# A change to a kernel

A Trainium2 kernel in Tile for eight cores. Each change is traced through the code before it is run; then its result is given, and at the end why.

## The inputs

From the reference program:

~~~python
kernel_name = 'mk_recurrent_d1_jaxref_r4_8a3611'
~~~

The reference program's inputs, by name, type and shape, before any split over the cores:

~~~text
L0_attn_x: bfloat16 [1, 4096, 256]
L0_attn_time_decay: bfloat16 [256]
L0_attn_time_first: bfloat16 [256]
L0_attn_time_mix_k: bfloat16 [1, 1, 256]
L0_attn_time_mix_v: bfloat16 [1, 1, 256]
L0_attn_time_mix_r: bfloat16 [1, 1, 256]
L0_attn_Wk: bfloat16 [256, 256]
L0_attn_Wv: bfloat16 [256, 256]
L0_attn_Wr: bfloat16 [256, 256]
L0_attn_Wo: bfloat16 [256, 256]
L0_ffn_cn_w1: bfloat16 [256, 256]
L0_ffn_cn_b1: bfloat16 [256]
L0_ffn_cn_w2: bfloat16 [256, 128]
L0_ffn_cn_b2: bfloat16 [128]
L0_ffn_cn_w3: bfloat16 [128, 64]
L0_ffn_cn_b3: bfloat16 [64]
L0_ffn_cn_w4: bfloat16 [64, 1]
L0_ffn_cn_b4: bfloat16 [1]
L0_ffn_gc_w1: bfloat16 [256, 128]
L0_ffn_gc_b1: bfloat16 [128]
L0_ffn_gc_w2: bfloat16 [128, 64]
L0_ffn_gc_b2: bfloat16 [64]
L0_ffn_gc_w3: bfloat16 [64, 1]
L0_ffn_gc_b3: bfloat16 [1]
L0_ffn_adaptive_range: bfloat16 [1]
~~~

## The kernel

This version passes the check below.

~~~python
import numpy as np
import ml_dtypes
from concourse import mybir
import concourse.bass as bass
from concourse.masks import make_identity
from concourse.libnrt import PhysicalAddress, get_dma_mask_from_physical, logical_to_physical_core_id
A = mybir.AluOpType
F = mybir.ActivationFunctionType
AX = mybir.AxisListType.X
f32 = mybir.dt.float32
bf = mybir.dt.bfloat16
LNEXP_SET = "natural_log_exp_and_others"
GELU_SET = "gelu_and_others"
EXP_SET = "exp_and_others"
def input_shard_spec():
    return {"L0_attn_x": (None, ("core_a", "core_b", "hbm"), None)}
def _rank_table():
    t = np.zeros((8, 128, 32), np.float32)
    for r in range(8):
        e = np.zeros((8, 2), np.float32)
        if r:
            e[r - 1] = 1.0
        t[r, :, 0:16] = e.reshape(-1)
        for j in range(8):
            t[r, :, 16 + j] = 512.0 * (r - 1 - j) if j < r else 0.0
            t[r, :, 24 + j] = 0.0 if j < r else 1e38
    return t
def _ramp_rows():
    n = 511 - np.arange(512)
    r = np.zeros((4, 512), np.float32)
    r[0::2] = 256 * (n // 256)
    r[1::2] = n % 256
    return r
def kernel(tc, ins, outs):
    nc = tc.nc
    with nc.allow_low_precision(reason="bf16 intermediates of a bf16 kernel"), tc.manual_schedule():
        _body(tc, nc, ins, outs[0])
def _body(tc, nc, ins, out):
    V, S, T, G, Y = nc.vector, nc.scalar, nc.tensor, nc.gpsimd, nc.sync
    I = {k.replace("L0_attn_", "").replace("L0_ffn_", ""): v[(slice(None),) * len(v.shape)] for k, v in ins.items()}
    RG = [list(range(8))]
    with tc.sbuf_pool(name="s", bufs=1) as P, \
            tc.psum_pool(name="pk", bufs=2) as PK, \
            tc.psum_pool(name="pr", bufs=1) as PR, \
            tc.psum_pool(name="ph", bufs=1) as PH, \
            tc.psum_pool(name="pm", bufs=3) as PM:
        def sb(name, shape, dt=bf):
            return P.tile(shape, dt, name=name)
        def mm(name, shape, dt=f32):
            return PM.tile(shape, dt, name=name, tag="mm")
        dump = PR.tile([128, 512], f32, name="dump")
        def warm(n):
            for _ in range(n):
                T.matmul(dump[:, 0:128], lhsT=ident[:], rhs=ident[:], start=True, stop=True)
        xt = sb("xt", [128, 4, 256])
        xv = I["x"][0].rearrange("(n p) c -> p n c", p=128)
        Y.dma_start(out=xt[:, 0:2], in_=xv[:, 0:2])
        Y.dma_start(out=xt[:, 2:4], in_=xv[:, 2:4])
        W = {}
        def loadw(n):
            W[n] = sb("w_" + n, [128, 2, 256])
            Y.dma_start(out=W[n][:], in_=I[n].rearrange("(c p) d -> p c d", p=128))
        stA = sb("stA", [10, 128])
        stB = sb("stB", [6, 128])
        def loadrow(q, t_, row, n):
            a = I[n]
            a = a[0, 0] if len(a.shape) == 3 else a
            q.dma_start(out=t_[row:row + 2, :], in_=a.rearrange("(c p) -> c p", p=128))
        loadrow(Y, stA, 4, "time_mix_k")
        loadw("Wk")
        loadrow(Y, stA, 6, "time_mix_v")
        loadrow(Y, stA, 8, "time_mix_r")
        loadw("Wv")
        loadw("cn_w1")
        loadw("Wr")
        loadw("Wo")
        gw1 = sb("gw1", [128, 2, 128])
        Y.dma_start(out=gw1[:], in_=I["gc_w1"].rearrange("(c p) d -> p c d", p=128))
        w2 = sb("w2", [128, 2, 128])
        Y.dma_start(out=w2[:], in_=I["cn_w2"].rearrange("(c p) d -> p c d", p=128))
        w3 = sb("w3", [128, 64])
        Y.dma_start(out=w3[:], in_=I["cn_w3"])
        gw2 = sb("gw2", [128, 64])
        Y.dma_start(out=gw2[:], in_=I["gc_w2"])
        b1r = sb("b1r", [2, 128])
        Y.dma_start(out=b1r[:], in_=I["cn_b1"].rearrange("(c p) -> c p", p=128))
        brow = sb("brow", [1, 4])
        S.preload_act_table_set(LNEXP_SET)
        V.memset(stB[:], 0.0)
        eps = sb("eps", [128, 1], f32)
        V.memset(eps[:], 1e-5)
        ones = sb("ones", [128, 256])
        V.memset(ones[:], 1.0)
        sgn = sb("sgn", [128, 2], f32)
        V.memset(sgn[0:64, 0:1], -1.0)
        V.memset(sgn[64:128, 0:1], 1.0)
        V.memset(sgn[0:64, 1:2], 1.0)
        V.memset(sgn[64:128, 1:2], -1.0)
        ident = sb("ident", [128, 128])
        make_identity(nc, ident[:])
        warm(30)
        loadrow(G, stA, 0, "time_decay")
        loadrow(G, stA, 2, "time_first")
        pid = G.partition_id()
        tab = sb("tab", [128, 32], f32)
        tdram = nc.inline_tensor(_rank_table(), "rank_table")
        G.dma_start(out=tab[:], in_=tdram[bass.ds(pid, 1)].rearrange("o p k -> (o p) k"))
        rrow = sb("rrow", [4, 512])
        rdram = nc.inline_tensor(_ramp_rows().astype(ml_dtypes.bfloat16), "ramp_rows")
        G.dma_start(out=rrow[:], in_=rdram[:, :])
        ind = sb("ind", [2, 512])
        G.memset(ind[:], 1.0)
        G.affine_select(out=ind[:], in_=ind[:], compare_op=A.is_ge, fill=0.0, base=0, pattern=[[1, 512]], channel_multiplier=-256)
        G.affine_select(out=ind[:], in_=ind[:], compare_op=A.is_ge, fill=0.0, base=255, pattern=[[-1, 512]], channel_multiplier=256)
        st = sb("st", [128, 4, 6], f32)
        mv = sb("mv", [128, 4, 2], f32)
        lnv = sb("lnv", [128, 4], f32)
        rstd = sb("rstd", [128, 4], f32)
        xn = sb("xn", [128, 4, 256])
        xT = sb("xT", [128, 2, 514])
        zero = sb("zero", [128, 1], f32)
        V.memset(zero[:], 0.0)
        def stats(h):
            for i in (2 * h, 2 * h + 1):
                V.bn_stats(st[:, i], xt[:, i])
            for i in (2 * h, 2 * h + 1):
                V.bn_aggr(mv[:, i], st[:, i])
            hs = slice(2 * h, 2 * h + 2)
            S.activation(lnv[:, hs], mv[:, hs, 1], F.Ln, bias=eps[:])
            S.activation(rstd[:, hs], lnv[:, hs], F.Exp, scale=-0.5)
        def norm_tile(i):
            V.tensor_scalar(xn[:, i], xt[:, i], mv[:, i, 0:1], rstd[:, i:i + 1], A.subtract, A.mult)
            tp = mm(f"tp{i}", [128, 2, 128], bf)
            for c in range(2):
                T.transpose(tp[:, c], xn[:, i, c * 128:(c + 1) * 128], ident[:])
            return tp
        def evac(i, tp):
            V.tensor_copy(xT[:, :, 2 + i * 128:130 + i * 128], tp[:])
        WA, WB = {}, {}
        col = sb("col", [128, 10], f32)
        om = sb("om", [128, 6], f32)
        def wtrans(n, c):
            tp = mm(f"t{n}{c}", [128, 256], bf)
            for d in range(2):
                T.transpose(tp[:, d * 128:(d + 1) * 128], W[n][:, d, c * 128:(c + 1) * 128], ident[:])
            return tp
        def wevac(q, n, c, tp):
            if c == 0:
                WA[n] = sb("A" + n, [128, 2, 256])
                WB[n] = sb("B" + n, [128, 2, 256])
            S.activation(WA[n][:, c], tp[:], F.Copy, scale=col[:, 4 + 2 * q + c:5 + 2 * q + c])
            S.activation(WB[n][:, c], tp[:], F.Copy, scale=om[:, 2 * q + c:2 * q + c + 1])
        small = dump[:, 128:256]
        stats(0)
        stats(1)
        T.matmul(dump[:, 128:138], lhsT=stA[:], rhs=ident[0:10, 0:10], start=True, stop=True)
        wk0 = wtrans("Wk", 0)
        t0 = norm_tile(0)
        t1 = norm_tile(1)
        V.tensor_copy(col[:], dump[:, 128:138])
        V.tensor_scalar(om[:], col[:, 4:10], -1.0, 1.0, A.mult, A.add)
        evac(0, t0)
        warm(3)
        t2 = norm_tile(2)
        evac(1, t1)
        ew0 = sb("ew0", [128, 2], f32)
        S.activation(ew0[:], col[:, 0:2], F.Exp)
        wevac(0, "Wk", 0, wk0)
        wk1 = wtrans("Wk", 1)
        warm(3)
        t3 = norm_tile(3)
        evac(2, t2)
        warm(3)
        wevac(0, "Wk", 1, wk1)
        evac(3, t3)
        mine1 = sb("mine1", [128, 2], f32)
        V.tensor_copy(mine1[:], xT[:, :, 513])
        ev1 = sb("ev1", [128, 8, 2], f32)
        wn0 = sb("wn0", [128, 2], f32)
        G.tensor_scalar(wn0[:], ew0[:], -1.0, None, A.mult)
        w4c = sb("w4c", [128, 2, 4])
        wb = wn0[:].unsqueeze(2).to_broadcast([128, 2, 2])
        G.tensor_copy(w4c[:, :, 0:2], wb)
        G.tensor_tensor(w4c[:, :, 2:4], wb, w4c[:, :, 0:2], A.subtract)
        w4p = mm("w4p", [4, 2, 128], bf)
        w4r = sb("w4r", [4, 2, 128])
        for c in range(2):
            T.transpose(w4p[:, c], w4c[:, c], ident[:])
        S.activation(w4r[:], w4p[:], F.Copy)
        with tc.collective(replica_groups=RG, shared_outs=[ev1[:]], sems=1) as cc:
            inc = cc.remote_dma_broadcast_einops(ev1[:], mine1[:], remote_sem=cc.sems[0], repeat="R p f -> S p R f")
            cc.wait_inc(cc.sems[0], inc, acquire=[ev1[:]])
        wn = sb("wn", [128, 2], f32)
        G.tensor_tensor(wn[:], w4c[:, :, 0], w4c[:, :, 2], A.add)
        for n, w, row in (("cn_b2", 128, 0), ("gc_b1", 128, 1), ("cn_b3", 64, 2), ("gc_b2", 64, 3)):
            G.dma_start(out=stB[row:row + 1, 0:w], in_=I[n].unsqueeze(0))
        for n, row in (("cn_w4", 4), ("gc_w3", 5)):
            G.dma_start(out=stB[row:row + 1, 0:64], in_=I[n].rearrange("p o -> o p"))
        for i, n in enumerate(("cn_b4", "gc_b3", "adaptive_range")):
            G.dma_start(out=brow[:, i:i + 1], in_=I[n].unsqueeze(0))
        k = [PK.tile([128, 512], f32, name=f"k{c}", tag="k") for c in range(2)]
        def proj(dst, n, c, ramp=False):
            cs_ = slice(c * 128, (c + 1) * 128)
            for i in range(2):
                T.matmul(dst, lhsT=WA[n][:, i, cs_], rhs=xT[:, i, 2:514], start=(i == 0), stop=False, skip_group_check=True)
            if ramp:
                T.matmul(dst, lhsT=w4r[:, c], rhs=rrow[:], start=False, stop=False, skip_group_check=True)
                for i in range(2):
                    T.matmul(dst[:, 1:512], lhsT=WB[n][:, i, cs_], rhs=xT[:, i, 2:513], start=False, stop=False, skip_group_check=True)
            else:
                for i in range(2):
                    T.matmul(dst, lhsT=WB[n][:, i, cs_], rhs=xT[:, i, 1:513], start=False, stop=(i == 1), skip_group_check=True)
        for c in range(2):
            proj(k[c][:], "Wk", c, ramp=True)
        pr1 = sb("pr1", [128, 8, 2], f32)
        V.tensor_tensor(pr1[:], ev1[:], tab[:, 0:16].rearrange("p (j f) -> p j f", j=8), A.mult)
        V.tensor_reduce(xT[:, :, 1], pr1[:].rearrange("p j f -> p f j"), AX, A.add)
        for c in range(2):
            for i in range(2):
                T.matmul(k[c][:, 0:1], lhsT=WB["Wk"][:, i, c * 128:(c + 1) * 128], rhs=xT[:, i, 1:2], start=False, stop=(i == 1), skip_group_check=True)
        wv0 = wtrans("Wv", 0)
        wv1 = wtrans("Wv", 1)
        wevac(1, "Wv", 0, wv0)
        wevac(1, "Wv", 1, wv1)
        S.preload_act_table_set(EXP_SET)
        M = sb("M", [128, 2, 513], f32)
        mine2 = sb("mine2", [128, 8], f32)
        we = sb("we", [128, 2, 512])
        v = sb("v", [128, 2, 512])
        junk = sb("junk", [128, 512])
        V.memset(M[:, :, 0], -1e38)
        w1 = W["cn_w1"]
        w1t = sb("w1t", [128, 2, 256])
        V.tensor_scalar(w1t[:, 0], w1[:, 1], sgn[:, 0:1], None, A.mult)
        V.tensor_scalar(w1t[:, 1], w1[:, 0], sgn[:, 1:2], None, A.mult)
        for c in range(2):
            V.tensor_tensor_scan(M[:, c, 1:513], zero[:].to_broadcast([128, 512]), k[c][:], -1e38, A.add, A.max)
            V.tensor_scalar(mine2[:, 3 * c:3 * c + 1], M[:, c, 512:513], -1.0, None, A.mult)
        vps = []
        for c in range(2):
            vp = mm(f"v{c}", [128, 512])
            proj(vp[:], "Wv", c)
            vps.append(vp)
        for c in range(2):
            for i in range(4):
                T.matmul(dump[:, 140 + c:141 + c], lhsT=xn[:, i, c * 128:(c + 1) * 128], rhs=ones[:, 0:1], start=(i == 0), stop=(i == 3))
        for c in range(2):
            S.activation(we[:, c], k[c][:], F.Exp, bias=mine2[:, 3 * c:3 * c + 1], accum_out=mine2[:, 3 * c + 2:3 * c + 3])
            S.activation(v[:, c], vps[c][:], F.Copy)
        V.tensor_copy(mine2[:, 6:8], dump[:, 140:142])
        ew = sb("ew", [128, 2], f32)
        V.tensor_scalar(ew[:], wn[:], -1.0, None, A.mult)
        sgb = sb("sgb", [128, 2], f32)
        V.tensor_tensor(sgb[:], wn[:], col[:, 2:4], A.add)
        WD = sb("WD", [128, 2, 8], f32)
        for c in range(2):
            V.scalar_tensor_tensor(WD[:, c], tab[:, 16:24], ew[:, c:c + 1], tab[:, 24:32], A.mult, A.add)
        V.tensor_scalar(sgb[:], sgb[:], -0.5, None, A.mult)
        for c in range(2):
            V.tensor_tensor_reduce(junk[:], we[:, c], v[:, c], 1.0, 0.0, A.mult, A.add, accum_out=mine2[:, 3 * c + 1:3 * c + 2])
        ev2 = sb("ev2", [128, 8, 8], f32)
        with tc.collective(replica_groups=RG, shared_outs=[ev2[:]], sems=1) as cc:
            inc = cc.remote_dma_broadcast_einops(ev2[:], mine2[:], remote_sem=cc.sems[0], repeat="R p f -> S p R f")
            cc.wait_inc(cc.sems[0], inc, acquire=[ev2[:]])
        X12 = sb("X12", [128, 4, 512])
        def x12(i, eng):
            xp = mm(f"x12{i}", [128, 512])
            for o, wm in ((0, w1), (256, w1t)):
                for c in range(2):
                    T.matmul(xp[:, o:o + 256], lhsT=xT[:, c, 2 + i * 128:130 + i * 128], rhs=wm[:, c], start=(c == 0), stop=(c == 1))
            if eng is S:
                S.activation(X12[:, i], xp[:], F.Copy)
            else:
                V.tensor_copy(X12[:, i], xp[:])
        wr0 = wtrans("Wr", 0)
        wevac(2, "Wr", 0, wr0)
        x12(0, V)
        x12(1, V)
        wr1 = wtrans("Wr", 1)
        wevac(2, "Wr", 1, wr1)
        T.matmul(dump[:, 144:150], lhsT=stB[:], rhs=ident[0:6, 0:6], start=True, stop=True)
        T.matmul(dump[:, 150:153], lhsT=ones[0:1, 0:128], rhs=brow[0:1, 0:3], start=True, stop=True)
        cb = sb("cb", [128, 4], f32)
        V.tensor_copy(cb[:], dump[:, 144:148])
        w4b = sb("w4b", [128, 2])
        V.tensor_copy(w4b[:], dump[:, 148:150])
        sc = sb("sc", [128, 4], f32)
        V.tensor_scalar(sc[:, 0:2], dump[:, 150:152], 0.5, None, A.mult)
        V.tensor_scalar(sc[:, 2:3], dump[:, 152:153], 0.3, None, A.mult)
        V.tensor_scalar(sc[:, 3:4], dump[:, 152:153], 0.7, None, A.mult)
        arI = sb("arI", [128, 128])
        V.tensor_scalar(arI[:], ident[:], sc[:, 2:3], None, A.mult)
        h1 = [PH.tile([128, 2, 256], f32, name=f"h1{h}") for h in range(2)]
        for h in range(2):
            T.matmul(h1[h][:].rearrange("p a b -> p (a b)"), lhsT=b1r[:], rhs=ind[:], start=True, stop=False, skip_group_check=True)
            for o in range(2):
                for c in range(2):
                    T.matmul(h1[h][:, o], lhsT=w1[:, c, o * 128:(o + 1) * 128], rhs=xT[:, c, 2 + h * 256:258 + h * 256], start=False, stop=False, skip_group_check=True)
        x12(2, S)
        e4 = ev2[:, :, 0:6].rearrange("p j (c s) -> p c s j", c=2)
        NL = sb("NL", [128, 2, 8], f32)
        V.tensor_tensor(NL[:], e4[:, :, 0], WD[:], A.add)
        nO = sb("nO", [128, 2], f32)
        V.tensor_reduce(nO[:], NL[:], AX, A.min)
        wt = sb("wt", [128, 2, 8], f32)
        V.tensor_tensor(wt[:], NL[:], nO[:].unsqueeze(2).to_broadcast([128, 2, 8]), A.subtract)
        Cc = sb("Cc", [128, 2], f32)
        V.scalar_tensor_tensor(Cc[:], ew[:], -512.0, nO[:], A.mult, A.subtract)
        S.activation(wt[:], wt[:], F.Exp, scale=-1.0)
        e = sb("e", [128, 2, 512], f32)
        ea = sb("ea", [128, 2, 512], f32)
        eb = sb("eb", [128, 2, 512], f32)
        A2 = sb("A2", [128, 2, 512], f32)
        B2 = sb("B2", [128, 2, 512])
        thr = sb("thr", [128, 2, 512])
        th = sb("th", [128, 2, 512], f32)
        sg = sb("sg", [128, 2, 512])
        sr = sb("sr", [128, 2, 512])
        def rproj(c):
            rp = mm(f"r{c}", [128, 512])
            proj(rp[:], "Wr", c)
            S.activation(thr[:, c], rp[:], F.Tanh, scale=0.5)
        rproj(0)
        for c in range(2):
            V.scalar_tensor_tensor(e[:, c], M[:, c, 0:512], Cc[:, c:c + 1], k[c][:], A.max, A.subtract)
            V.tensor_scalar(ea[:, c], e[:, c], 0.0, None, A.min)
            G.tensor_tensor(eb[:, c], e[:, c], ea[:, c], A.subtract)
            S.activation(A2[:, c], ea[:, c], F.Exp)
            if c == 0:
                PQ = sb("PQ", [128, 2, 2], f32)
                pq8 = sb("pq8", [128, 2, 2, 8], f32)
                for s_ in range(2):
                    V.tensor_tensor(pq8[:, :, s_], e4[:, :, 1 + s_], wt[:], A.mult)
                V.tensor_reduce(PQ[:], pq8[:], AX, A.add)
        S.activation(B2[:, 0], eb[:, 0], F.Exp, scale=-1.0)
        S.activation(B2[:, 1], eb[:, 1], F.Exp, scale=-1.0)
        S.preload_act_table_set(GELU_SET)
        pS = sb("pS", [128, 2, 513])
        qS = sb("qS", [128, 2, 513])
        gm = sb("gm", [128, 2])
        gms = sb("gms", [128, 2], f32)
        V.tensor_reduce(gms[:], ev2[:, :, 6:8].rearrange("p j f -> p f j"), AX, A.add)
        V.tensor_copy(pS[:, :, 0], PQ[:, :, 0])
        V.tensor_copy(qS[:, :, 0], PQ[:, :, 1])
        V.tensor_scalar(gm[:], gms[:], 1.0 / 4096, None, A.mult)
        x12(3, V)
        bv = sb("bv", [128, 2, 512])
        def scan(dst, c, data, init):
            V.tensor_tensor_scan(dst[:, c, 1:513], A2[:, c], data[:, c], init, A.mult, A.add)
        tw = sb("tw", [128, 4, 256])
        cs = sb("cs", [128, 3, 4], f32)
        cd = sb("cd", [128, 4], f32)
        negc = sb("negc", [128, 4], f32)
        g1 = sb("g1", [128, 2, 2, 256])
        g2 = sb("g2", [128, 2, 256])
        g3 = sb("g3", [64, 2, 256])
        t4 = sb("t4", [128, 3, 4], f32)
        dg1 = sb("dg1", [128, 4, 128])
        dg2 = sb("dg2", [128, 2, 4, 128])
        dg3 = sb("dg3", [128, 2, 4, 128])
        uu = sb("uu", [128, 4, 4], f32)
        ab3 = sb("ab3", [128, 2, 4], f32)
        tm = sb("tm", [128, 2, 4], f32)
        base = sb("base", [128, 1], f32)
        baseI = sb("baseI", [128, 128])
        num = sb("num", [128, 2, 512])
        den = sb("den", [128, 2, 512])
        qm = sb("qm", [128, 2, 512])
        gh1 = sb("gh1", [128, 1])
        gh2 = sb("gh2", [64, 1])
        thg = sb("thg", [128, 1], f32)
        def cyc_a(cy, h):
            if cy:
                for j in range(2):
                    t_ = 2 * h + j
                    for o in range(2):
                        osl = slice(o * 128, (o + 1) * 128)
                        x2s = slice(256 + o * 128, 256 + (o + 1) * 128)
                        dst = h1[h][:, o, j * 128:(j + 1) * 128]
                        if cy == 1:
                            T.matmul(dst, lhsT=X12[:, t_, x2s], rhs=dg1[:, t_], start=False, stop=False, skip_group_check=True)
                        else:
                            T.matmul(dst, lhsT=X12[:, t_, x2s], rhs=dg2[:, 1, t_], start=False, stop=False, skip_group_check=True)
                            T.matmul(dst, lhsT=X12[:, t_, osl], rhs=dg2[:, 0, t_], start=False, stop=True, skip_group_check=True)
            S.activation(g1[:, h], h1[h][:], F.Gelu)
        def cyc_b(cy, h):
            hp = mm(f"h2{cy}{h}", [128, 256])
            for c in range(2):
                T.matmul(hp[:], lhsT=w2[:, c], rhs=g1[:, h, c], start=(c == 0), stop=(c == 1))
            warm(4)
            S.activation(g2[:, h], hp[:], F.Gelu, bias=cb[:, 0:1])
        def cyc_c(cy, h):
            hp = mm(f"h3{cy}{h}", [64, 256])
            T.matmul(hp[:], lhsT=w3[:], rhs=g2[:, h], start=True, stop=True)
            warm(4)
            S.activation(g3[:, h], hp[:], F.Gelu, bias=cb[0:64, 2:3])
        def cyc_d(cy, h):
            c0 = 160 + 8 * h
            for j in range(2):
                T.matmul(dump[:, c0 + j:c0 + j + 1], lhsT=g3[:, h, j * 128:(j + 1) * 128], rhs=w4b[0:64, 0:1], start=True, stop=True)
            warm(4)
            hs = slice(2 * h, 2 * h + 2)
            S.activation(t4[:, cy, hs], dump[:, c0:c0 + 2], F.Tanh, scale=0.5, bias=sc[:, 0:1])
        def cyc_e(cy, h):
            hs = slice(2 * h, 2 * h + 2)
            if cy == 0:
                for t_ in (2 * h, 2 * h + 1):
                    V.scalar_tensor_tensor(dg1[:, t_], arI[:], t4[:, 0, t_:t_ + 1], baseI[:], A.mult, A.add)
                G.tensor_scalar(cs[:, 0, hs], t4[:, 0, hs], sc[:, 2:3], base[:, 0:1], A.mult, A.add)
                G.tensor_scalar(negc[:, hs], cs[:, 0, hs], -1.0, None, A.mult)
            elif cy == 1:
                for t_ in (2 * h, 2 * h + 1):
                    V.scalar_tensor_tensor(dg2[:, 1, t_], arI[:], t4[:, 1, t_:t_ + 1], baseI[:], A.mult, A.add)
                    V.tensor_scalar(dg2[:, 0, t_], dg2[:, 1, t_], negc[:, t_:t_ + 1], None, A.mult)
                G.tensor_scalar(cs[:, 1, hs], t4[:, 1, hs], sc[:, 2:3], base[:, 0:1], A.mult, A.add)
                G.tensor_tensor(cd[:, hs], negc[:, hs], cs[:, 1, hs], A.mult)
                G.tensor_scalar(uu[:, 0, hs], cd[:, hs], 1.0, None, A.add)
                G.tensor_tensor(uu[:, 1, hs], cs[:, 0, hs], cs[:, 1, hs], A.add)
                G.tensor_tensor(uu[:, 2, hs], negc[:, hs], cs[:, 1, hs], A.subtract)
            else:
                V.tensor_scalar(cs[:, 2, hs], t4[:, 2, hs], sc[:, 2:3], base[:, 0:1], A.mult, A.add)
                V.tensor_tensor(tm[:, 0, hs], cs[:, 2, hs], uu[:, 2, hs], A.mult)
                V.tensor_tensor(tm[:, 1, hs], cs[:, 2, hs], uu[:, 0, hs], A.mult)
                V.tensor_tensor(ab3[:, :, hs], tm[:, :, hs], uu[:, 0:2, hs], A.add)
                for t_ in (2 * h, 2 * h + 1):
                    for s_ in range(2):
                        V.tensor_scalar(dg3[:, s_, t_], ident[:], ab3[:, s_, t_:t_ + 1], None, A.mult)
        def sigma(c):
            S.activation(th[:, c], e[:, c], F.Tanh, scale=0.5, bias=sgb[:, c:c + 1])
            G.tensor_scalar(sg[:, c], th[:, c], 0.5, 0.5, A.mult, A.add)
        def denom(c):
            V.tensor_scalar(qm[:, c], qS[:, c, 0:512], 1.0, None, A.subtract)
            V.tensor_tensor(den[:, c], qm[:, c], sg[:, c], A.mult)
        def numer(c):
            V.tensor_tensor(num[:, c], pS[:, c, 0:512], v[:, c], A.subtract)
            V.tensor_tensor(num[:, c], num[:, c], sg[:, c], A.mult)
            V.tensor_tensor(num[:, c], num[:, c], v[:, c], A.add)
            G.tensor_tensor(num[:, c], num[:, c], sr[:, c], A.mult)
        def twist(dst, src, sg_):
            G.tensor_scalar(tw[:, :, dst:dst + 64], xn[:, :, src:src + 64], sg_, None, A.mult)
        V.tensor_tensor(bv[:, 0], B2[:, 0], v[:, 0], A.mult)
        scan(qS, 0, B2, PQ[:, 0, 1:2])
        scan(pS, 0, bv, PQ[:, 0, 0:1])
        V.tensor_tensor(bv[:, 1], B2[:, 1], v[:, 1], A.mult)
        for c in range(2):
            T.matmul(dump[:, 154:155], lhsT=gw1[:, c], rhs=gm[:, c:c + 1], start=(c == 0), stop=(c == 1))
        cyc_a(0, 0)
        S.activation(gh1[:], dump[:, 154:155], F.Gelu, bias=cb[:, 1:2])
        T.matmul(dump[0:64, 155:156], lhsT=gw2[:], rhs=gh1[:], start=True, stop=True)
        cyc_a(0, 1)
        S.activation(gh2[:], dump[0:64, 155:156], F.Gelu, bias=cb[0:64, 3:4])
        T.matmul(dump[:, 156:157], lhsT=w4b[0:64, 1:2].to_broadcast([64, 128]), rhs=gh2[:], start=True, stop=True)
        rproj(1)
        cyc_b(0, 0)
        S.activation(thg[:], dump[:, 156:157], F.Tanh, scale=0.5, bias=sc[:, 1:2])
        G.tensor_scalar(base[:], thg[:], sc[:, 3:4], 0.1, A.mult, A.add)
        for c in range(2):
            G.tensor_scalar(sr[:, c], thr[:, c], 0.5, 0.5, A.mult, A.add)
        cyc_b(0, 1)
        cyc_c(0, 0)
        sigma(0)
        cyc_c(0, 1)
        V.tensor_scalar(baseI[:], ident[:], base[:, 0:1], None, A.mult)
        cyc_d(0, 0)
        sigma(1)
        cyc_d(0, 1)
        scan(qS, 1, B2, PQ[:, 1, 1:2])
        cyc_e(0, 0)
        cyc_a(1, 0)
        cyc_e(0, 1)
        scan(pS, 1, bv, PQ[:, 1, 0:1])
        WoT = sb("WoT", [128, 2, 256])
        tp = mm("tWo", [128, 2, 256], bf)
        for c in range(2):
            for d in range(2):
                T.transpose(tp[:, c, d * 128:(d + 1) * 128], W["Wo"][:, d, c * 128:(c + 1) * 128], ident[:])
        S.activation(WoT[:], tp[:], F.Copy, scale=0.5)
        cyc_a(1, 1)
        cyc_b(1, 0)
        cyc_b(1, 1)
        denom(0)
        numer(0)
        cyc_c(1, 0)
        cyc_c(1, 1)
        cyc_d(1, 0)
        cyc_d(1, 1)
        cyc_e(1, 0)
        cyc_a(2, 0)
        cyc_e(1, 1)
        for a_ in ((0, 128, 1.0), (64, 192, -1.0), (128, 0, -1.0), (192, 64, 1.0)):
            twist(*a_)
        denom(1)
        cyc_a(2, 1)
        cyc_b(2, 0)
        cyc_b(2, 1)
        numer(1)
        cyc_c(2, 0)
        cyc_c(2, 1)
        cyc_d(2, 0)
        cyc_d(2, 1)
        tz = sb("tz", [128, 2, 512])
        zps = []
        for h in range(2):
            cyc_e(2, h)
            zp = mm(f"z{h}", [128, 2, 256])
            for j in range(2):
                T.matmul(zp[:, j], lhsT=dg3[:, 0, 2 * h + j], rhs=xn[:, 2 * h + j], start=True, stop=False)
                T.matmul(zp[:, j], lhsT=dg3[:, 1, 2 * h + j], rhs=tw[:, 2 * h + j], start=False, stop=True)
            S.activation(tz[:, h], zp[:].rearrange("p a b -> p (a b)"), F.Tanh, scale=0.5)
            zps.append(zp)
        gz = sb("gz", [128, 2, 512])
        for h in range(2):
            V.scalar_tensor_tensor(gz[:, h], tz[:, h], 1.0, zps[h][:].rearrange("p a b -> p (a b)"), A.add, A.mult)
        ld = sb("ld", [128, 2, 512], f32)
        rd = sb("rd", [128, 2, 512])
        rw = sb("rw", [128, 2, 512])
        ot = [sb(f"ot{i}", [128, 256]) for i in range(4)]
        sgt = sb("sgt", [128, 4, 256])
        S.preload_act_table_set(LNEXP_SET)
        for h in range(2):
            ts_ = slice(h * 256, h * 256 + 256)
            S.activation(ld[:, :, ts_], den[:, :, ts_], F.Ln, bias=1.0)
            S.activation(rd[:, :, ts_], ld[:, :, ts_], F.Exp, scale=-1.0)
        for h in range(2):
            ts_ = slice(h * 256, h * 256 + 256)
            V.tensor_tensor(rw[:, :, ts_], num[:, :, ts_], rd[:, :, ts_], A.mult)
            warm(8)
            for i in (2 * h, 2 * h + 1):
                sp = mm(f"sp{i}", [128, 256])
                for c in range(2):
                    T.matmul(sp[:], lhsT=rw[:, c, i * 128:(i + 1) * 128], rhs=WoT[:, c], start=(c == 0), stop=(c == 1))
                V.tensor_tensor(sgt[:, i], sp[:], gz[:, h, (i % 2) * 256:(i % 2 + 1) * 256], A.mult)
                V.tensor_tensor(ot[i][:], sgt[:, i], xt[:, i], A.add)
        rc = [sb(f"rc{i}", [128, 7, 256]) for i in range(4)]
        ov = out[0].rearrange("(r n p) c -> n p r c", r=8, p=128)
        with tc.collective(replica_groups=RG, shared_outs=[r_[:] for r_ in rc], sems=4) as cc:
            for arm in tc.SwitchCoreId([mybir.EngineType.Pool, mybir.EngineType.SP], n=512):
                r = arm.logical % 8
                first = arm.logical - r
                par = arm.node_id_4 & 1
                dst = logical_to_physical_core_id(first, par, trn_type="TRN2")
                if r == 0:
                    tot = sum(bin(get_dma_mask_from_physical(logical_to_physical_core_id(first + q, par, trn_type="TRN2"), dst)).count("1") for q in range(1, 8))
                    cc.wait_entry_barrier(synchronizes=[r_[:] for r_ in rc])
                    for i in range(4):
                        Y.dma_start(out=ov[i][:, 0], in_=ot[i][:])
                        cc.wait_inc(cc.sems[i], tot, acquire=[rc[i][:]])
                        Y.dma_start(out=ov[i][:, 1:8], in_=rc[i][:])
                else:
                    pa = PhysicalAddress.from_phys(dst, node_id=arm.node_id_4)
                    mask = get_dma_mask_from_physical(int(arm) % 128, dst)
                    for i in range(4):
                        cc.remote_dma(rc[i][:, r - 1], ot[i][:], remote_sem=cc.sems[i], pid=pa.pnc, routing_id=pa.rid, dma_engine_mask=mask)
~~~

## The check

Each version is built for the chip and then run in the instruction-level simulator with its race detector on. The run must end, and the outputs must be finite and agree with the reference within bounds. A version can fail by a data race, a semaphore race, a deadlock, NaN or inf, wrong values, a read of memory that it has not written, or a refusal by the build. The simulator fills memory that was never written with NaN and refuses most reads of bytes that still belong to an earlier tile. Tile gives a tile its slot at its first write; tiles of one tag take their slots in the order in which the code first writes them, while other ready work may be reordered; a deadlock over slots is found when the kernel is built.

## Change 1, to the kernel above

~~~diff
--- before.py
+++ after.py
@@ -48,7 +48,9 @@
             return P.tile(shape, dt, name=name)
         def mm(name, shape, dt=f32):
             return PM.tile(shape, dt, name=name, tag="mm")
-        dump = PR.tile([128, 512], f32, name="dump")
+        dump = PR.tile([128, 128], f32, name="dump", tag="tiny")
+        def tiny(name, shape):
+            return PR.tile(shape, f32, name=name, tag="tiny")
         def warm(n):
             for _ in range(n):
                 T.matmul(dump[:, 0:128], lhsT=ident[:], rhs=ident[:], start=True, stop=True)
@@ -150,14 +152,14 @@
                 WB[n] = sb("B" + n, [128, 2, 256])
             S.activation(WA[n][:, c], tp[:], F.Copy, scale=col[:, 4 + 2 * q + c:5 + 2 * q + c])
             S.activation(WB[n][:, c], tp[:], F.Copy, scale=om[:, 2 * q + c:2 * q + c + 1])
-        small = dump[:, 128:256]
         stats(0)
         stats(1)
-        T.matmul(dump[:, 128:138], lhsT=stA[:], rhs=ident[0:10, 0:10], start=True, stop=True)
+        colp = mm("colp", [128, 10])
+        T.matmul(colp[:], lhsT=stA[:], rhs=ident[0:10, 0:10], start=True, stop=True)
         wk0 = wtrans("Wk", 0)
         t0 = norm_tile(0)
         t1 = norm_tile(1)
-        V.tensor_copy(col[:], dump[:, 128:138])
+        V.tensor_copy(col[:], colp[:])
         V.tensor_scalar(om[:], col[:, 4:10], -1.0, 1.0, A.mult, A.add)
         evac(0, t0)
         warm(3)
@@ -210,58 +212,17 @@
             else:
                 for i in range(2):
                     T.matmul(dst, lhsT=WB[n][:, i, cs_], rhs=xT[:, i, 1:513], start=False, stop=(i == 1), skip_group_check=True)
-        for c in range(2):
-            proj(k[c][:], "Wk", c, ramp=True)
-        pr1 = sb("pr1", [128, 8, 2], f32)
-        V.tensor_tensor(pr1[:], ev1[:], tab[:, 0:16].rearrange("p (j f) -> p j f", j=8), A.mult)
-        V.tensor_reduce(xT[:, :, 1], pr1[:].rearrange("p j f -> p f j"), AX, A.add)
-        for c in range(2):
-            for i in range(2):
-                T.matmul(k[c][:, 0:1], lhsT=WB["Wk"][:, i, c * 128:(c + 1) * 128], rhs=xT[:, i, 1:2], start=False, stop=(i == 1), skip_group_check=True)
         wv0 = wtrans("Wv", 0)
+        proj(k[0][:], "Wk", 0, ramp=True)
         wv1 = wtrans("Wv", 1)
         wevac(1, "Wv", 0, wv0)
+        proj(k[1][:], "Wk", 1, ramp=True)
         wevac(1, "Wv", 1, wv1)
         S.preload_act_table_set(EXP_SET)
-        M = sb("M", [128, 2, 513], f32)
-        mine2 = sb("mine2", [128, 8], f32)
-        we = sb("we", [128, 2, 512])
-        v = sb("v", [128, 2, 512])
-        junk = sb("junk", [128, 512])
-        V.memset(M[:, :, 0], -1e38)
         w1 = W["cn_w1"]
         w1t = sb("w1t", [128, 2, 256])
         V.tensor_scalar(w1t[:, 0], w1[:, 1], sgn[:, 0:1], None, A.mult)
         V.tensor_scalar(w1t[:, 1], w1[:, 0], sgn[:, 1:2], None, A.mult)
-        for c in range(2):
-            V.tensor_tensor_scan(M[:, c, 1:513], zero[:].to_broadcast([128, 512]), k[c][:], -1e38, A.add, A.max)
-            V.tensor_scalar(mine2[:, 3 * c:3 * c + 1], M[:, c, 512:513], -1.0, None, A.mult)
-        vps = []
-        for c in range(2):
-            vp = mm(f"v{c}", [128, 512])
-            proj(vp[:], "Wv", c)
-            vps.append(vp)
-        for c in range(2):
-            for i in range(4):
-                T.matmul(dump[:, 140 + c:141 + c], lhsT=xn[:, i, c * 128:(c + 1) * 128], rhs=ones[:, 0:1], start=(i == 0), stop=(i == 3))
-        for c in range(2):
-            S.activation(we[:, c], k[c][:], F.Exp, bias=mine2[:, 3 * c:3 * c + 1], accum_out=mine2[:, 3 * c + 2:3 * c + 3])
-            S.activation(v[:, c], vps[c][:], F.Copy)
-        V.tensor_copy(mine2[:, 6:8], dump[:, 140:142])
-        ew = sb("ew", [128, 2], f32)
-        V.tensor_scalar(ew[:], wn[:], -1.0, None, A.mult)
-        sgb = sb("sgb", [128, 2], f32)
-        V.tensor_tensor(sgb[:], wn[:], col[:, 2:4], A.add)
-        WD = sb("WD", [128, 2, 8], f32)
-        for c in range(2):
-            V.scalar_tensor_tensor(WD[:, c], tab[:, 16:24], ew[:, c:c + 1], tab[:, 24:32], A.mult, A.add)
-        V.tensor_scalar(sgb[:], sgb[:], -0.5, None, A.mult)
-        for c in range(2):
-            V.tensor_tensor_reduce(junk[:], we[:, c], v[:, c], 1.0, 0.0, A.mult, A.add, accum_out=mine2[:, 3 * c + 1:3 * c + 2])
-        ev2 = sb("ev2", [128, 8, 8], f32)
-        with tc.collective(replica_groups=RG, shared_outs=[ev2[:]], sems=1) as cc:
-            inc = cc.remote_dma_broadcast_einops(ev2[:], mine2[:], remote_sem=cc.sems[0], repeat="R p f -> S p R f")
-            cc.wait_inc(cc.sems[0], inc, acquire=[ev2[:]])
         X12 = sb("X12", [128, 4, 512])
         def x12(i, eng):
             xp = mm(f"x12{i}", [128, 512])
@@ -272,31 +233,80 @@
                 S.activation(X12[:, i], xp[:], F.Copy)
             else:
                 V.tensor_copy(X12[:, i], xp[:])
+        pr1 = sb("pr1", [128, 8, 2], f32)
+        V.tensor_tensor(pr1[:], ev1[:], tab[:, 0:16].rearrange("p (j f) -> p j f", j=8), A.mult)
+        V.tensor_reduce(xT[:, :, 1], pr1[:].rearrange("p j f -> p f j"), AX, A.add)
+        for c in range(2):
+            for i in range(2):
+                T.matmul(k[c][:, 0:1], lhsT=WB["Wk"][:, i, c * 128:(c + 1) * 128], rhs=xT[:, i, 1:2], start=False, stop=(i == 1), skip_group_check=True)
+        M = sb("M", [128, 2, 513], f32)
+        mine2 = sb("mine2", [128, 8], f32)
+        we = sb("we", [128, 2, 512])
+        v = sb("v", [128, 2, 512])
+        junk = sb("junk", [128, 512])
+        V.memset(M[:, :, 0], -1e38)
+        for c in range(2):
+            V.tensor_tensor_scan(M[:, c, 1:513], zero[:].to_broadcast([128, 512]), k[c][:], -1e38, A.add, A.max)
+            V.tensor_scalar(mine2[:, 3 * c:3 * c + 1], M[:, c, 512:513], -1.0, None, A.mult)
+        smp = tiny("smp", [128, 2])
+        x12(0, S)
+        x12(1, S)
+        vps = []
+        for c in range(2):
+            vp = mm(f"v{c}", [128, 512])
+            proj(vp[:], "Wv", c)
+            vps.append(vp)
+            S.activation(we[:, c], k[c][:], F.Exp, bias=mine2[:, 3 * c:3 * c + 1], accum_out=mine2[:, 3 * c + 2:3 * c + 3])
+            S.activation(v[:, c], vp[:], F.Copy)
+        for c in range(2):
+            for i in range(4):
+                T.matmul(smp[:, c:c + 1], lhsT=xn[:, i, c * 128:(c + 1) * 128], rhs=ones[:, 0:1], start=(i == 0), stop=(i == 3))
+        V.tensor_copy(mine2[:, 6:8], smp[:])
+        ew = sb("ew", [128, 2], f32)
+        V.tensor_scalar(ew[:], wn[:], -1.0, None, A.mult)
+        sgb = sb("sgb", [128, 2], f32)
+        V.tensor_tensor(sgb[:], wn[:], col[:, 2:4], A.add)
+        WD = sb("WD", [128, 2, 8], f32)
+        for c in range(2):
+            V.scalar_tensor_tensor(WD[:, c], tab[:, 16:24], ew[:, c:c + 1], tab[:, 24:32], A.mult, A.add)
+        V.tensor_scalar(sgb[:], sgb[:], -0.5, None, A.mult)
+        for c in range(2):
+            V.tensor_tensor_reduce(junk[:], we[:, c], v[:, c], 1.0, 0.0, A.mult, A.add, accum_out=mine2[:, 3 * c + 1:3 * c + 2])
+        ev2 = sb("ev2", [128, 8, 8], f32)
+        with tc.collective(replica_groups=RG, shared_outs=[ev2[:]], sems=1) as cc:
+            inc = cc.remote_dma_broadcast_einops(ev2[:], mine2[:], remote_sem=cc.sems[0], repeat="R p f -> S p R f")
+            cc.wait_inc(cc.sems[0], inc, acquire=[ev2[:]])
         wr0 = wtrans("Wr", 0)
+        wr1 = wtrans("Wr", 1)
         wevac(2, "Wr", 0, wr0)
-        x12(0, V)
-        x12(1, V)
-        wr1 = wtrans("Wr", 1)
         wevac(2, "Wr", 1, wr1)
-        T.matmul(dump[:, 144:150], lhsT=stB[:], rhs=ident[0:6, 0:6], start=True, stop=True)
-        T.matmul(dump[:, 150:153], lhsT=ones[0:1, 0:128], rhs=brow[0:1, 0:3], start=True, stop=True)
+        cbp = tiny("cbp", [128, 9])
+        T.matmul(cbp[:, 0:6], lhsT=stB[:], rhs=ident[0:6, 0:6], start=True, stop=True)
+        T.matmul(cbp[:, 6:9], lhsT=ones[0:1, 0:128], rhs=brow[0:1, 0:3], start=True, stop=True)
+        x12(2, V)
         cb = sb("cb", [128, 4], f32)
-        V.tensor_copy(cb[:], dump[:, 144:148])
+        V.tensor_copy(cb[:], cbp[:, 0:4])
         w4b = sb("w4b", [128, 2])
-        V.tensor_copy(w4b[:], dump[:, 148:150])
+        V.tensor_copy(w4b[:], cbp[:, 4:6])
         sc = sb("sc", [128, 4], f32)
-        V.tensor_scalar(sc[:, 0:2], dump[:, 150:152], 0.5, None, A.mult)
-        V.tensor_scalar(sc[:, 2:3], dump[:, 152:153], 0.3, None, A.mult)
-        V.tensor_scalar(sc[:, 3:4], dump[:, 152:153], 0.7, None, A.mult)
+        V.tensor_scalar(sc[:, 0:2], cbp[:, 6:8], 0.5, None, A.mult)
+        V.tensor_scalar(sc[:, 2:3], cbp[:, 8:9], 0.3, None, A.mult)
+        V.tensor_scalar(sc[:, 3:4], cbp[:, 8:9], 0.7, None, A.mult)
         arI = sb("arI", [128, 128])
         V.tensor_scalar(arI[:], ident[:], sc[:, 2:3], None, A.mult)
         h1 = [PH.tile([128, 2, 256], f32, name=f"h1{h}") for h in range(2)]
-        for h in range(2):
+        def h1_init(h):
             T.matmul(h1[h][:].rearrange("p a b -> p (a b)"), lhsT=b1r[:], rhs=ind[:], start=True, stop=False, skip_group_check=True)
             for o in range(2):
                 for c in range(2):
                     T.matmul(h1[h][:, o], lhsT=w1[:, c, o * 128:(o + 1) * 128], rhs=xT[:, c, 2 + h * 256:258 + h * 256], start=False, stop=False, skip_group_check=True)
-        x12(2, S)
+        thr = sb("thr", [128, 2, 512])
+        rps = []
+        for c in range(2):
+            rp = mm(f"r{c}", [128, 512])
+            proj(rp[:], "Wr", c)
+            rps.append(rp)
+        S.activation(thr[:, 0], rps[0][:], F.Tanh, scale=0.5)
         e4 = ev2[:, :, 0:6].rearrange("p j (c s) -> p c s j", c=2)
         NL = sb("NL", [128, 2, 8], f32)
         V.tensor_tensor(NL[:], e4[:, :, 0], WD[:], A.add)
@@ -312,28 +322,29 @@
         eb = sb("eb", [128, 2, 512], f32)
         A2 = sb("A2", [128, 2, 512], f32)
         B2 = sb("B2", [128, 2, 512])
-        thr = sb("thr", [128, 2, 512])
         th = sb("th", [128, 2, 512], f32)
         sg = sb("sg", [128, 2, 512])
         sr = sb("sr", [128, 2, 512])
-        def rproj(c):
-            rp = mm(f"r{c}", [128, 512])
-            proj(rp[:], "Wr", c)
-            S.activation(thr[:, c], rp[:], F.Tanh, scale=0.5)
-        rproj(0)
+        S.activation(thr[:, 1], rps[1][:], F.Tanh, scale=0.5)
+        h1_init(0)
+        h1_init(1)
+        WoT = sb("WoT", [128, 2, 256])
+        tp = mm("tWo", [128, 2, 256], bf)
+        for c in range(2):
+            for d in range(2):
+                T.transpose(tp[:, c, d * 128:(d + 1) * 128], W["Wo"][:, d, c * 128:(c + 1) * 128], ident[:])
         for c in range(2):
             V.scalar_tensor_tensor(e[:, c], M[:, c, 0:512], Cc[:, c:c + 1], k[c][:], A.max, A.subtract)
             V.tensor_scalar(ea[:, c], e[:, c], 0.0, None, A.min)
-            G.tensor_tensor(eb[:, c], e[:, c], ea[:, c], A.subtract)
+            V.tensor_scalar(eb[:, c], e[:, c], 0.0, None, A.max)
             S.activation(A2[:, c], ea[:, c], F.Exp)
+            S.activation(B2[:, c], eb[:, c], F.Exp, scale=-1.0)
             if c == 0:
                 PQ = sb("PQ", [128, 2, 2], f32)
                 pq8 = sb("pq8", [128, 2, 2, 8], f32)
                 for s_ in range(2):
                     V.tensor_tensor(pq8[:, :, s_], e4[:, :, 1 + s_], wt[:], A.mult)
                 V.tensor_reduce(PQ[:], pq8[:], AX, A.add)
-        S.activation(B2[:, 0], eb[:, 0], F.Exp, scale=-1.0)
-        S.activation(B2[:, 1], eb[:, 1], F.Exp, scale=-1.0)
         S.preload_act_table_set(GELU_SET)
         pS = sb("pS", [128, 2, 513])
         qS = sb("qS", [128, 2, 513])
@@ -343,7 +354,6 @@
         V.tensor_copy(pS[:, :, 0], PQ[:, :, 0])
         V.tensor_copy(qS[:, :, 0], PQ[:, :, 1])
         V.tensor_scalar(gm[:], gms[:], 1.0 / 4096, None, A.mult)
-        x12(3, V)
         bv = sb("bv", [128, 2, 512])
         def scan(dst, c, data, init):
             V.tensor_tensor_scan(dst[:, c, 1:513], A2[:, c], data[:, c], init, A.mult, A.add)
@@ -357,10 +367,7 @@
         t4 = sb("t4", [128, 3, 4], f32)
         dg1 = sb("dg1", [128, 4, 128])
         dg2 = sb("dg2", [128, 2, 4, 128])
-        dg3 = sb("dg3", [128, 2, 4, 128])
         uu = sb("uu", [128, 4, 4], f32)
-        ab3 = sb("ab3", [128, 2, 4], f32)
-        tm = sb("tm", [128, 2, 4], f32)
         base = sb("base", [128, 1], f32)
         baseI = sb("baseI", [128, 128])
         num = sb("num", [128, 2, 512])
@@ -387,20 +394,17 @@
             hp = mm(f"h2{cy}{h}", [128, 256])
             for c in range(2):
                 T.matmul(hp[:], lhsT=w2[:, c], rhs=g1[:, h, c], start=(c == 0), stop=(c == 1))
-            warm(4)
             S.activation(g2[:, h], hp[:], F.Gelu, bias=cb[:, 0:1])
         def cyc_c(cy, h):
             hp = mm(f"h3{cy}{h}", [64, 256])
             T.matmul(hp[:], lhsT=w3[:], rhs=g2[:, h], start=True, stop=True)
-            warm(4)
             S.activation(g3[:, h], hp[:], F.Gelu, bias=cb[0:64, 2:3])
         def cyc_d(cy, h):
-            c0 = 160 + 8 * h
+            h4p = mm(f"h4{cy}{h}", [128, 2])
             for j in range(2):
-                T.matmul(dump[:, c0 + j:c0 + j + 1], lhsT=g3[:, h, j * 128:(j + 1) * 128], rhs=w4b[0:64, 0:1], start=True, stop=True)
-            warm(4)
+                T.matmul(h4p[:, j:j + 1], lhsT=g3[:, h, j * 128:(j + 1) * 128], rhs=w4b[0:64, 0:1], start=True, stop=True)
             hs = slice(2 * h, 2 * h + 2)
-            S.activation(t4[:, cy, hs], dump[:, c0:c0 + 2], F.Tanh, scale=0.5, bias=sc[:, 0:1])
+            S.activation(t4[:, cy, hs], h4p[:], F.Tanh, scale=0.5, bias=sc[:, 0:1])
         def cyc_e(cy, h):
             hs = slice(2 * h, 2 * h + 2)
             if cy == 0:
@@ -416,15 +420,22 @@
                 G.tensor_tensor(cd[:, hs], negc[:, hs], cs[:, 1, hs], A.mult)
                 G.tensor_scalar(uu[:, 0, hs], cd[:, hs], 1.0, None, A.add)
                 G.tensor_tensor(uu[:, 1, hs], cs[:, 0, hs], cs[:, 1, hs], A.add)
-                G.tensor_tensor(uu[:, 2, hs], negc[:, hs], cs[:, 1, hs], A.subtract)
             else:
                 V.tensor_scalar(cs[:, 2, hs], t4[:, 2, hs], sc[:, 2:3], base[:, 0:1], A.mult, A.add)
-                V.tensor_tensor(tm[:, 0, hs], cs[:, 2, hs], uu[:, 2, hs], A.mult)
-                V.tensor_tensor(tm[:, 1, hs], cs[:, 2, hs], uu[:, 0, hs], A.mult)
-                V.tensor_tensor(ab3[:, :, hs], tm[:, :, hs], uu[:, 0:2, hs], A.add)
                 for t_ in (2 * h, 2 * h + 1):
-                    for s_ in range(2):
-                        V.tensor_scalar(dg3[:, s_, t_], ident[:], ab3[:, s_, t_:t_ + 1], None, A.mult)
+                    V.scalar_tensor_tensor(z[:, t_], tw3[:, t_], cs[:, 2, t_:t_ + 1], o3[:, t_], A.mult, A.add)
+        z = sb("z", [128, 4, 256])
+        o3 = sb("o3", [128, 4, 256])
+        tw3 = sb("tw3", [128, 4, 256])
+        o3a = sb("o3a", [128, 256])
+        QUARTERS = ((0, 128, 1.0), (64, 192, -1.0), (128, 0, -1.0), (192, 64, 1.0))
+        def out3(h):
+            hs = slice(2 * h, 2 * h + 2)
+            for t_ in (2 * h, 2 * h + 1):
+                V.tensor_scalar(o3a[:], xn[:, t_], uu[:, 0, t_:t_ + 1], None, A.mult)
+                V.scalar_tensor_tensor(o3[:, t_], tw[:, t_], uu[:, 1, t_:t_ + 1], o3a[:], A.mult, A.add)
+            for dst, src, sg_ in QUARTERS:
+                G.tensor_scalar(tw3[:, hs, dst:dst + 64], o3[:, hs, src:src + 64], sg_, None, A.mult)
         def sigma(c):
             S.activation(th[:, c], e[:, c], F.Tanh, scale=0.5, bias=sgb[:, c:c + 1])
             G.tensor_scalar(sg[:, c], th[:, c], 0.5, 0.5, A.mult, A.add)
@@ -438,79 +449,73 @@
             G.tensor_tensor(num[:, c], num[:, c], sr[:, c], A.mult)
         def twist(dst, src, sg_):
             G.tensor_scalar(tw[:, :, dst:dst + 64], xn[:, :, src:src + 64], sg_, None, A.mult)
+        for a_ in QUARTERS:
+            twist(*a_)
         V.tensor_tensor(bv[:, 0], B2[:, 0], v[:, 0], A.mult)
         scan(qS, 0, B2, PQ[:, 0, 1:2])
         scan(pS, 0, bv, PQ[:, 0, 0:1])
         V.tensor_tensor(bv[:, 1], B2[:, 1], v[:, 1], A.mult)
-        for c in range(2):
-            T.matmul(dump[:, 154:155], lhsT=gw1[:, c], rhs=gm[:, c:c + 1], start=(c == 0), stop=(c == 1))
+        gcp0 = tiny("gcp0", [128, 1])
+        for c in range(2):
+            T.matmul(gcp0[:], lhsT=gw1[:, c], rhs=gm[:, c:c + 1], start=(c == 0), stop=(c == 1))
+        S.activation(gh1[:], gcp0[:], F.Gelu, bias=cb[:, 1:2])
         cyc_a(0, 0)
-        S.activation(gh1[:], dump[:, 154:155], F.Gelu, bias=cb[:, 1:2])
-        T.matmul(dump[0:64, 155:156], lhsT=gw2[:], rhs=gh1[:], start=True, stop=True)
+        gcp1 = tiny("gcp1", [64, 1])
+        T.matmul(gcp1[:], lhsT=gw2[:], rhs=gh1[:], start=True, stop=True)
+        S.activation(gh2[:], gcp1[:], F.Gelu, bias=cb[0:64, 3:4])
         cyc_a(0, 1)
-        S.activation(gh2[:], dump[0:64, 155:156], F.Gelu, bias=cb[0:64, 3:4])
-        T.matmul(dump[:, 156:157], lhsT=w4b[0:64, 1:2].to_broadcast([64, 128]), rhs=gh2[:], start=True, stop=True)
-        rproj(1)
         cyc_b(0, 0)
-        S.activation(thg[:], dump[:, 156:157], F.Tanh, scale=0.5, bias=sc[:, 1:2])
+        gcp2 = tiny("gcp2", [128, 1])
+        T.matmul(gcp2[:], lhsT=w4b[0:64, 1:2].to_broadcast([64, 128]), rhs=gh2[:], start=True, stop=True)
+        S.activation(thg[:], gcp2[:], F.Tanh, scale=0.5, bias=sc[:, 1:2])
         G.tensor_scalar(base[:], thg[:], sc[:, 3:4], 0.1, A.mult, A.add)
+        cyc_b(0, 1)
+        scan(qS, 1, B2, PQ[:, 1, 1:2])
+        V.tensor_scalar(baseI[:], ident[:], base[:, 0:1], None, A.mult)
         for c in range(2):
             G.tensor_scalar(sr[:, c], thr[:, c], 0.5, 0.5, A.mult, A.add)
-        cyc_b(0, 1)
         cyc_c(0, 0)
+        cyc_c(0, 1)
+        x12(3, S)
+        cyc_d(0, 0)
+        cyc_d(0, 1)
+        scan(pS, 1, bv, PQ[:, 1, 0:1])
+        cyc_e(0, 0)
+        cyc_e(0, 1)
         sigma(0)
-        cyc_c(0, 1)
-        V.tensor_scalar(baseI[:], ident[:], base[:, 0:1], None, A.mult)
-        cyc_d(0, 0)
+        cyc_a(1, 0)
         sigma(1)
-        cyc_d(0, 1)
-        scan(qS, 1, B2, PQ[:, 1, 1:2])
-        cyc_e(0, 0)
-        cyc_a(1, 0)
-        cyc_e(0, 1)
-        scan(pS, 1, bv, PQ[:, 1, 0:1])
-        WoT = sb("WoT", [128, 2, 256])
-        tp = mm("tWo", [128, 2, 256], bf)
-        for c in range(2):
-            for d in range(2):
-                T.transpose(tp[:, c, d * 128:(d + 1) * 128], W["Wo"][:, d, c * 128:(c + 1) * 128], ident[:])
-        S.activation(WoT[:], tp[:], F.Copy, scale=0.5)
         cyc_a(1, 1)
         cyc_b(1, 0)
         cyc_b(1, 1)
+        S.activation(WoT[:], tp[:], F.Copy, scale=0.5)
+        numer(0)
         denom(0)
-        numer(0)
         cyc_c(1, 0)
         cyc_c(1, 1)
         cyc_d(1, 0)
         cyc_d(1, 1)
         cyc_e(1, 0)
-        cyc_a(2, 0)
         cyc_e(1, 1)
-        for a_ in ((0, 128, 1.0), (64, 192, -1.0), (128, 0, -1.0), (192, 64, 1.0)):
-            twist(*a_)
+        for h in range(2):
+            cyc_a(2, h)
+        for h in range(2):
+            cyc_b(2, h)
+        out3(0)
+        numer(1)
         denom(1)
-        cyc_a(2, 1)
-        cyc_b(2, 0)
-        cyc_b(2, 1)
-        numer(1)
-        cyc_c(2, 0)
-        cyc_c(2, 1)
-        cyc_d(2, 0)
-        cyc_d(2, 1)
+        out3(1)
+        for h in range(2):
+            cyc_c(2, h)
+        for h in range(2):
+            cyc_d(2, h)
         tz = sb("tz", [128, 2, 512])
-        zps = []
+        gz = sb("gz", [128, 2, 512])
         for h in range(2):
             cyc_e(2, h)
-            zp = mm(f"z{h}", [128, 2, 256])
-            for j in range(2):
-                T.matmul(zp[:, j], lhsT=dg3[:, 0, 2 * h + j], rhs=xn[:, 2 * h + j], start=True, stop=False)
-                T.matmul(zp[:, j], lhsT=dg3[:, 1, 2 * h + j], rhs=tw[:, 2 * h + j], start=False, stop=True)
-            S.activation(tz[:, h], zp[:].rearrange("p a b -> p (a b)"), F.Tanh, scale=0.5)
-            zps.append(zp)
-        gz = sb("gz", [128, 2, 512])
-        for h in range(2):
-            V.scalar_tensor_tensor(gz[:, h], tz[:, h], 1.0, zps[h][:].rearrange("p a b -> p (a b)"), A.add, A.mult)
+            S.activation(tz[:, h], z[:, 2 * h:2 * h + 2].rearrange("p a b -> p (a b)"), F.Tanh, scale=0.5)
+        for h in range(2):
+            V.scalar_tensor_tensor(gz[:, h], tz[:, h], 1.0, z[:, 2 * h:2 * h + 2].rearrange("p a b -> p (a b)"), A.add, A.mult)
         ld = sb("ld", [128, 2, 512], f32)
         rd = sb("rd", [128, 2, 512])
         rw = sb("rw", [128, 2, 512])
@@ -524,7 +529,6 @@
         for h in range(2):
             ts_ = slice(h * 256, h * 256 + 256)
             V.tensor_tensor(rw[:, :, ts_], num[:, :, ts_], rd[:, :, ts_], A.mult)
-            warm(8)
             for i in (2 * h, 2 * h + 1):
                 sp = mm(f"sp{i}", [128, 256])
                 for c in range(2):
~~~

### Trace

1. Hunks in order:
   - `dump` shrinks to [128,128] in tag "tiny" of `PR` (bufs=1), and a helper `tiny` joins it.
   - `colp` moves into tag "mm" (3 slots). `small` goes.
   - The `k` projections interleave with `wv0`, `wv1`. The column-0 fix, scan, `v` and second collective move later. `smp` is tiny.
   - `x12(0)` and `x12(1)` move before `v`, and `x12(2)` moves after `cbp` (tiny).
   - Both `r` projections come before the `h1_init` calls. `tWo` is transposed early and evacuated late.
   - `eb` is now a max on Vector, and the `B2` exps move into the loop.
   - The `warm` calls in the cycles and tail go. `h4p` is an mm tile.
   - `dg3`, `ab3`, `tm` and `uu[:, 2]` go. `z`, `o3`, `tw3`, `o3a` and `out3` arrive.
   - The twists move earlier. `gcp0`, `gcp1`, `gcp2` are tiny, and `x12(3)` moves to after `cyc_c(0, 1)`.

2. PSUM banks. `PK` takes 2, `PR` 1 (one tag, one slot), `PH` 2 and `PM` 3, so 8 of 8. The largest tile in each tag is at most 2 KiB per partition. The Trainium skill page on PSUM gives 8 banks of 2 KiB, so it fits.

3. Does any write to `dump` come after `smp` needs its slot? The remaining calls are `warm(30)` and three `warm(3)`, all before the first collective. The calls in `cyc_b`, `cyc_c`, `cyc_d` and the `warm(8)` are deleted. The slot passes to `smp` after them.

4. The other tiny tiles, in order:
   - `smp` is read by `V.tensor_copy(mine2[:, 6:8], smp[:])`, which is written before `cbp`'s matmuls.
   - `cbp` is read by five Vector lines, all before `gcp0`.
   - `gcp0` is read by `gh1`'s activation before `gcp1`, which itself needs `gh1`.
   - `gcp1` is read by `gh2` before `gcp2`, and `gcp2` by `thg`.
   
   Each release precedes the next first write in the code, so no cycle arises.

5. The mm slots at the start. `colp`, `tWk0` and `tp0` take all three. `tp1` is first written in `norm_tile(1)`, while `colp`'s reader `V.tensor_copy(col[:], colp[:])` stands after it. Does this lock? On Vector the queue is xn tile 0, xn tile 1, then the `col` copy. None of those needs `tp1`; the copy needs only the `colp` matmul, which TensorE issued earlier. TensorE stalls at `tp1`, Vector goes on and frees `colp`, and `tp1` gets the slot. So there is no cycle. `evac(0, t0)` stands after the `col` copy and frees `tp0` for `tp2`.

6. The mm slots in the middle. `tp2`, `wk1`, `tp3` make three, after `wk0` was evacuated by `wevac(0, "Wk", 0, wk0)` and `tp1` by `evac(1, t1)`. Then `w4p` is read at once, `wv0` and `wv1` are two, and `x120`, `x121` are copied by Scalar at their own lines. `v0`, `v1` are each read inside the loop. `wr0`, `wr1` are evacuated before `x12(2, V)`. `r0`, `r1` are both read before `tWo` is written.

7. `tWo` then holds one slot until `S.activation(WoT[:], tp[:]...)` after `cyc_b(1, 1)`. In between come `h200`, `h201`, `h300`, `h301`, `x123`, `h400`, `h401`, `h210`, `h211`, each with its Scalar reader directly after its matmuls. Two slots suffice: every release needed precedes its request in the code. Does `tp` still name `tWo` there? Those in `norm_tile`, `wtrans` and `wevac` are local, and the body does not rebind it. The later `h3`, `h4`, `sp` tiles meet three slots.

8. Accumulation bits. `smp` runs column 0 to its stop before column 1's `start`; the PSUM page says a first matmul clears bits of the bank, not data, so column 0 stays. `cbp` (0:6 then 6:9) and `h4p` (j = 0, 1) are single closed groups. `k[0]` and `k[1]` open once each with `start=(i == 0)`, cover columns 1:512 with `WB`, and the later column-0 matmul adds. Those between them write other banks. `h1` opens in `h1_init` and nothing else touches `PH`, so cycles 1 and 2 add as intended.

9. Producers before readers after the moves:
   - `x12(0, S)` needs `w1t`, written just above the `x12` definition.
   - `proj(vp[:], "Wv", c)` reads xT column 1, which `V.tensor_reduce(xT[:, :, 1]...)` writes earlier.
   - `cyc_a(1, h)` reads `X12` tiles 0 to 3; `x12(3, S)` precedes it.
   - `cyc_e(0, h)` reads `baseI`, written after `base`.
   - `numer(0)` needs `sg`, `sr`, `pS`; `sigma(0)`, the `sr` loop and the scan all precede.
   - `denom(1)` needs the second `qS` scan, which precedes.
   - `mine2` columns 0 to 7 are all written before the second broadcast.
   - `z`, `tw3`, `o3` are bound before any `cyc_e` call.

10. The algebra of the third rotation. Before: a = uu0 + c2·uu2 and b = uu1 + c2·uu0, with uu2 = −c0−c1 = −uu1. Now o = uu0·x + uu1·Jx and z = o + c2·Jo. Is J twice equal to −1? Quarter 0 of Jx is x[128:192]; quarter 0 of JJx is Jx[128:192] = −x[0:64]. Quarter 1 is −Jx[192:256] = −x[64:128]. Quarter 2 is −Jx[0:64] = −x[128:192], and quarter 3 is Jx[64:128] = −x[192:256]. So z = (uu0 − c2·uu1)x + (uu1 + c2·uu0)Jx, the same value. All four quarters of `tw3` are written for `hs`, so no byte of it is unwritten. The bf16 `o3a`, `o3` and `z` add roundings well under one percent of `z`.

11. `eb` as max(e, 0) equals e − min(e, 0). Legality: `G` touches only SBUF in `tw3` and the twists, and Vector reads at most one PSUM tensor. Two-SBUF-input Vector lines start at partition 0. `o3a` is reused across four tiles by Vector alone, and Tile orders those accesses.

12. Activation tables: `thr` uses Tanh while the exp set is loaded, and the skill's activation page lists tanh in `exp_and_others`. After the Gelu preload the functions are Gelu, Tanh and Copy, as earlier in the cycles.

13. Weighing. No certain fault turned up. The riskiest new access is the first write of `tp1` with `colp` still holding a slot; it is closed by `V.tensor_copy(col[:], colp[:])`, which depends on nothing behind `tp1`. The forecast is a pass, with a slot deadlock at the build as the residual risk.

Verdict before the run: it passes the check (chance of passing: 77 in 100).

### Result

The version passed the check.

## Why change 1 passed

A near version deadlocked:

~~~text
concourse.bass_interp.DeadlockException: Deadlock detected!
Tile scp_408 (needed by I-409, InstMatmult from kernel.py::286) is waiting for a slot of tag 'tiny' of pool 'pr' (bufs=1); all of that tag's slots are held by cbp_406.
If the tiles on a line above must be live at the same time, raise bufs= for their tag or give some of them another tag.
Core 0, ins I-411, InstMatmult from kernel.py::231 deadlocked waiting for instruction I-409, InstMatmult from kernel.py::286 to start in instruction I-411
Core 0, ins I-412, InstMatmult from kernel.py::231 deadlocked waiting for instruction I-411, InstMatmult from kernel.py::231 to start in instruction I-412
[cut]
~~~

From that version to this one:

~~~diff
--- before.py
+++ after.py
@@ -281,8 +281,7 @@
         wevac(2, "Wr", 0, wr0)
         wevac(2, "Wr", 1, wr1)
-        cbp = tiny("cbp", [128, 6])
-        T.matmul(cbp[:], lhsT=stB[:], rhs=ident[0:6, 0:6], start=True, stop=True)
-        scp = tiny("scp", [128, 3])
-        T.matmul(scp[:], lhsT=ones[0:1, 0:128], rhs=brow[0:1, 0:3], start=True, stop=True)
+        cbp = tiny("cbp", [128, 9])
+        T.matmul(cbp[:, 0:6], lhsT=stB[:], rhs=ident[0:6, 0:6], start=True, stop=True)
+        T.matmul(cbp[:, 6:9], lhsT=ones[0:1, 0:128], rhs=brow[0:1, 0:3], start=True, stop=True)
         x12(2, V)
         cb = sb("cb", [128, 4], f32)
@@ -291,7 +290,7 @@
         V.tensor_copy(w4b[:], cbp[:, 4:6])
         sc = sb("sc", [128, 4], f32)
-        V.tensor_scalar(sc[:, 0:2], scp[:, 0:2], 0.5, None, A.mult)
-        V.tensor_scalar(sc[:, 2:3], scp[:, 2:3], 0.3, None, A.mult)
-        V.tensor_scalar(sc[:, 3:4], scp[:, 2:3], 0.7, None, A.mult)
+        V.tensor_scalar(sc[:, 0:2], cbp[:, 6:8], 0.5, None, A.mult)
+        V.tensor_scalar(sc[:, 2:3], cbp[:, 8:9], 0.3, None, A.mult)
+        V.tensor_scalar(sc[:, 3:4], cbp[:, 8:9], 0.7, None, A.mult)
         arI = sb("arI", [128, 128])
         V.tensor_scalar(arI[:], ident[:], sc[:, 2:3], None, A.mult)
~~~

The weakest place is the single slot of tag `tiny` around the constants. The code gives the rule: `PR` has `bufs=1`, so the next tiny tile can be written only after every reader of the last has finished.

In the near version `scp` was a second tiny tile. Its matmul stood directly after the `cbp` matmul, before any reader of `cbp`. Those readers, starting with `V.tensor_copy(cb[:], cbp[:, 0:4])`, stand after `x12(2, V)`, whose Vector copy needs x12 matmuls queued on TensorE behind the `scp` matmul. The circle is `scp`, the slot of `cbp`, the Vector copies, the x12 matmuls, `scp`. The message names `scp_408` needed by I-409, the slot held by `cbp_406`, and I-411 waiting for I-409 to start. I-411 and I-412 both come from kernel.py::231, which lies above the first differing line and is the matmul line of `x12`; the rest is cut.

The passing version writes both results into one tile, `cbp = tiny("cbp", [128, 9])`, as `cbp[:, 0:6]` and `cbp[:, 6:9]`. The second matmul asks for no new slot, so TensorE goes on to x12, Vector copies it and then drains `cbp`. The next tiny tile, `gcp0`, is first written after all five readers. The second `start=True` clears has-written bits, not data, by the Trainium skill's PSUM page, so columns 0 to 5 survive.

On a chip. No chip run of this version is shown, and a pass in the simulator leaves that open.

The trace in hindsight. The forecast was right. Step 4 decided it: it walks the tiny tiles in order and finds each one's readers placed before the next first write, with `cbp`'s five Vector readers before `gcp0`. Step 8 covers the two column ranges sharing one tile. Step 5 closes soundly from Vector's queue, since the `col` copy needs nothing behind `tp1`. Step 13 ranks `tp1` riskiest, while the near run shows the tiny slot at `cbp` breaking. Step 10's "well under one percent" is an unworked guess; the pass settles only that the error fits the bounds. The residual slot-deadlock doubt is settled for the build.

To carry over. When small PSUM results are moved into a one-slot tag, check for each new tile that every reader of the previous tile can run without an instruction queued behind the new tile's first write on its engine. Include readers that wait behind another copy on their own engine.
